# A change to a kernel

A Trainium2 kernel in Tile for eight cores. Each change is traced through the code before it is run; then its result is given, and at the end why.

## The inputs

From the reference program:

~~~python
kernel_name = 'mk_seq_postln_d1_jaxref_r8_f0b7d1'
~~~

The reference program's inputs, by name, type and shape, before any split over the cores:

~~~text
L0_attn_w: bfloat16 [16, 256, 128]
L0_attn_Wq: bfloat16 [128, 128]
L0_attn_Wk: bfloat16 [128, 128]
L0_attn_Wv: bfloat16 [128, 128]
L0_attn_Wr: bfloat16 [128, 128]
L0_attn_u_bias: bfloat16 [16, 8]
L0_attn_v_bias: bfloat16 [16, 8]
L0_ffn_Wg: bfloat16 [128, 8]
L0_ffn_bg: bfloat16 [8]
L0_ffn_W1: bfloat16 [8, 128, 512]
L0_ffn_b1: bfloat16 [8, 512]
L0_ffn_W2: bfloat16 [8, 512, 128]
L0_ffn_b2: bfloat16 [8, 128]
~~~

## The kernel

This version passes the check below.

~~~python
import numpy as np
import ml_dtypes
import concourse.tile as tile
import concourse.bass as bass
from concourse import mybir
from concourse.replica_groups import get_cc_xor_peer_info
BF = mybir.dt.bfloat16
F32 = mybir.dt.float32
ACT = mybir.ActivationFunctionType
ALU = mybir.AluOpType
AX = mybir.AxisListType
C = 16
A = 16
ML = 48
NB = C + 1
MW = ML + NB
TOFF = 240
TW = 496
def _r(pos):
    inv = 1.0 / 10000.0 ** (np.arange(0, 128, 2) / 128.0)
    pos = np.asarray(pos, dtype=np.float64)
    e = np.zeros((128, pos.size))
    e[0::2] = np.sin(inv[:, None] * pos)
    e[1::2] = np.cos(inv[:, None] * pos)
    return e
def _tables():
    tl = np.arange(-(256 - C), 0)
    tu = np.arange(C + 1, 256)
    SL = np.concatenate([_r(255 - c + tl) for c in range(C)], 0)
    SU = np.concatenate([_r(tu - c - 257) for c in range(C)], 0)
    VL = np.linalg.svd(SL, full_matrices=False)[2][:ML]
    VU = np.linalg.svd(SU, full_matrices=False)[2][:ML]
    BL = (SL @ VL.T).reshape(C, 128, ML)
    BU = (SU @ VU.T).reshape(C, 128, ML)
    coef = np.zeros((128, C, 2, MW))
    e = np.arange(NB)
    for c in range(C):
        coef[:, c, 0, :ML] = BL[c]
        coef[:, c, 0, ML:] = _r(255 - c + e) * (e <= c)
        coef[:, c, 1, :NB] = _r(e - c - 257) * (e >= c + 2)
        coef[:, c, 1, NB:] = BU[c]
    T = np.zeros((128, TW))
    T[:ML, tl + TOFF] = VL
    T[ML + e, e + TOFF] = 1.0
    T[MW + np.arange(ML)[:, None], tu[None, :] + TOFF] = VU
    T[MW + ML, :] = 1.0
    return coef.reshape(128, C * 2 * MW).astype(ml_dtypes.bfloat16), T.astype(ml_dtypes.bfloat16)
def input_shard_spec():
    return {"L0_attn_w": (("core_a", "core_b", "hbm"), None, None)}
def kernel(tc, ins, outs):
    nc = tc.nc
    x, out = ins["L0_attn_w"], outs[0]
    coef_np, T_np = _tables()
    ident_np = np.eye(128)
    hm_np = ((np.arange(128)[:, None] // 8) % 4 == np.arange(4)[None, :]).astype(np.float32)
    cst_np = np.concatenate([ident_np.astype(ml_dtypes.bfloat16), hm_np.view(ml_dtypes.bfloat16), T_np], 1)
    one_d = nc.inline_tensor(np.ones((1, 256), ml_dtypes.bfloat16), name="one_c")
    sel_d = nc.inline_tensor(np.repeat(np.eye(8), 128, axis=1).astype(ml_dtypes.bfloat16), name="sel_c")
    coef_d = nc.inline_tensor(coef_np, name="coef_c")
    cst_d = nc.inline_tensor(cst_np, name="cst_c")
    SC = float(1.0 / np.sqrt(8.0).astype(np.float32))
    with tc.sbuf_pool(name="cst", bufs=1) as cp, tc.sbuf_pool(name="wk", bufs=2) as wk, \
            tc.psum_pool(name="ps", bufs=3) as ps, tc.psum_pool(name="pm", bufs=2) as pm:
        xq = cp.tile([128, 2, 2, 128], BF, name="xq")
        xn = cp.tile([128, 4, 128], BF, name="xn")
        wn = cp.tile([128, 4, 128], BF, name="wn")
        cst = cp.tile([128, 136], BF, name="cst")
        TTt = cp.tile([128, TW], BF, name="TTt")
        coef = cp.tile([128, C * 2 * MW], BF, name="coef")
        uv = cp.tile([128, 2], BF, name="uv")
        nc.sync.dma_start(out=xq[:], in_=x.rearrange("b (p t) d -> p b t d", t=2))
        nc.scalar.dma_start(out=cst[:], in_=cst_d[:, 0:136])
        nc.gpsimd.dma_start(out=wn[:, 0, :], in_=ins["L0_attn_Wq"][:, :])
        nc.sync.dma_start(out=wn[:, 1, :], in_=ins["L0_attn_Wr"][:, :])
        nc.sync.dma_start(out=uv[:, 1:2], in_=ins["L0_attn_v_bias"].rearrange("h (d o) -> (h d) o", o=1))
        nc.gpsimd.dma_start(out=uv[:, 0:1], in_=ins["L0_attn_u_bias"].rearrange("h (d o) -> (h d) o", o=1))
        nc.scalar.preload_act_table_set("natural_log_exp_and_others")
        nc.sync.dma_start(out=coef[:, 0:16 * MW], in_=coef_d[:, 0:16 * MW])
        nc.sync.dma_start(out=wn[:, 2, :], in_=ins["L0_attn_Wk"][:, :])
        nc.sync.dma_start(out=wn[:, 3, :], in_=ins["L0_attn_Wv"][:, :])
        nc.sync.dma_start(out=coef[:, 16 * MW:32 * MW], in_=coef_d[:, 16 * MW:32 * MW])
        nc.sync.dma_start(out=TTt[:], in_=cst_d[:, 136:136 + TW])
        w1 = cp.tile([128, 8, 512], BF, name="w1")
        w1b = cp.tile([128, 8, 512], BF, name="w1b")
        w1p = cp.tile([128, 8, 512], BF, name="w1p")
        for e in range(0, 8, 2):
            nc.sync.dma_start(out=w1[:, e:e + 2, :], in_=ins["L0_ffn_W1"][e:e + 2].rearrange("e d f -> d e f"))
            nc.sync.dma_start(out=w1b[:, e:e + 2, :], in_=ins["L0_ffn_W1"][e:e + 2, 127:128, :].rearrange("e o f -> o e f").broadcast_to([128, 2, 512]))
        nc.sync.dma_start(out=w1p[127:128, :, :], in_=ins["L0_ffn_b1"].rearrange("(o e) f -> o e f", o=1))
        x1ms = [cp.tile([128, 256], BF, name=f"x1m{I}") for I in range(2)]
        for t in x1ms:
            nc.sync.dma_start(out=t[127:128, :], in_=one_d[:, :])
        nc.sync.dma_start(out=xn[:], in_=x.rearrange("b (n p) d -> p (b n) d", p=128))
        wg = cp.tile([128, 8], BF, name="wg")
        nc.sync.dma_start(out=wg[:], in_=ins["L0_ffn_Wg"][:, :])
        bg = cp.tile([128, 8], BF, name="bg")
        nc.sync.dma_start(out=bg[:], in_=ins["L0_ffn_bg"].rearrange("(o e) -> o e", o=1).broadcast_to([128, 8]))
        sel = cp.tile([8, 8, 128], BF, name="sel")
        nc.sync.dma_start(out=sel[:], in_=sel_d[:, :].rearrange("k (e m) -> k e m", e=8))
        w2 = cp.tile([128, 8, 4, 128], BF, name="w2")
        for e in range(8):
            nc.sync.dma_start(out=w2[:, e, :, :], in_=ins["L0_ffn_W2"][e].rearrange("(g f) d -> f g d", f=128))
        ident = cst[:, 0:128]
        hm = cst[:, 128:136].bitcast(F32)
        TT = TTt
        wz = cp.tile([128, 512], BF, name="wz")
        nc.vector.memset(wz[:], 0.0)
        def warm(bank, k):
            for _ in range(k):
                nc.tensor.matmul(bank, wz[:, 0:128], wz[:], start=True, stop=True)
        WT = cp.tile([128, 2 * C + 1, 128], BF, name="WT")
        nc.vector.memset(WT[:, :, MW:128], 0.0)
        WTf = WT[:].rearrange("p c m -> p (c m)")
        qxv = cp.tile([128, 4, 2, 258], BF, name="qxv")
        nc.vector.memset(qxv[:, :, :, 256:258], 0.0)
        vx = cp.tile([128, 4, 16, 9], BF, name="vx")
        nc.gpsimd.memset(vx[:, :, :, 8:9], 1.0)
        onec = cp.tile([128, 1], BF, name="onec")
        nc.gpsimd.memset(onec[:], 1.0)
        eps = cp.tile([128, 1], F32, name="eps")
        nc.gpsimd.memset(eps[:], 1e-5)
        mh = cp.tile([128, 2], F32, name="mh")
        nc.gpsimd.memset(mh[:], -0.5)
        b2 = cp.tile([128, 128], BF, name="b2")
        nc.gpsimd.memset(b2[:], 0.0)
        nc.sync.dma_start(out=b2[0:8, :], in_=ins["L0_ffn_b2"][:, :])
        xg = cp.tile([128, 8, 128], BF, name="xg")
        rzs = cp.tile([128, 2, 2, 16, 1], F32, name="rzs")
        gbs = [cp.tile([128, 2, 128], BF, name=f"gb{I}") for I in range(2)]
        for g in gbs:
            nc.gpsimd.memset(g[:], 0.0)
        ev = [cp.tile([128 if k == 0 else 64, 8, 256], BF, name=f"ev{k}") for k in range(3)]
        for t in ev:
            nc.gpsimd.memset(t[:], 0.0)
        order = tc.manual_schedule(engines={mybir.EngineType.PE, mybir.EngineType.Activation, mybir.EngineType.DVE})
        order.__enter__()
        pq = pm.tile([128, 512], F32, name="pq", tag="m")
        warm(pq[:], 5)
        xT = cp.tile([128, 512], BF, name="xT")
        for b in range(2):
            pt = ps.tile([128, 2, 1024], BF, name="pt", tag="s")
            for t in range(2):
                nc.tensor.transpose(pt[:, 0, t * 128:(t + 1) * 128], xq[:, b, t, :], ident)
            dst = xT[:, b * 256:(b + 1) * 256].rearrange("p (i t) -> p t i", t=2)
            src = pt[:, 0, 0:256].rearrange("p (t i) -> p t i", t=2)
            if b:
                nc.scalar.copy(dst, src)
            else:
                nc.vector.tensor_copy(dst, src)
        wT = cp.tile([128, 4, 128], BF, name="wT")
        pw = ps.tile([128, 2, 512], BF, name="pw", tag="s")
        for i in range(2):
            nc.tensor.transpose(pw[:, 0, i * 128:(i + 1) * 128], wn[:, i, :], ident)
        nc.vector.tensor_copy(wT[:, 0:2, :], pw[:, 0, 0:256].rearrange("p (a b) -> p a b", a=2))
        bT = cp.tile([128, 2], F32, name="bT")
        nc.vector.tensor_copy(bT[:], uv[:])
        n = 4 * MW
        def rel_mm(gp):
            pr = ps.tile([128, 2, 512], F32, name="pr", tag="s")
            for k in range(2):
                g = 2 * gp + k
                nc.tensor.matmul(pr[:, k, 0:n], wT[:, 1, :], coef[:, g * n:(g + 1) * n], start=True, stop=True)
            return pr
        def rel_out(gp, pr):
            dst = WT[:, 8 * gp:8 * gp + 8, 0:MW].rearrange("p (k l) m -> p k l m", k=2)
            nc.scalar.copy(dst, pr[:, :, 0:n].rearrange("p k (l m) -> p k l m", m=MW))
        nc.tensor.matmul(pq[:], wT[:, 0, :], xT[:], start=True, stop=True)
        pr0 = rel_mm(0)
        pr1 = rel_mm(1)
        pk = pm.tile([128, 512], F32, name="pk", tag="m")
        pw2 = pk[:].bitcast(BF)
        for i in range(2):
            nc.tensor.transpose(pw2[:, i * 128:(i + 1) * 128], wn[:, 2 + i, :], ident)
        qv = cp.tile([128, 512], BF, name="qv")
        nc.vector.tensor_scalar(qv[:], pq[:], bT[:, 1:2], None, ALU.add)
        rel_out(0, pr0)
        rel_out(1, pr1)
        nc.scalar.copy(wT[:, 2:4, :], pw2[:, 0:256].rearrange("p (a b) -> p a b", a=2))
        pr2 = rel_mm(2)
        rel_out(2, pr2)
        for s in range(4):
            nc.vector.tensor_scalar(qxv[:, s, :, 0:256], qv[:].rearrange("p (b i) -> p b i", b=2), hm[:, s:s + 1], None, ALU.mult)
        kT = cp.tile([128, 512], BF, name="kT")
        nc.tensor.matmul(pk[:], wT[:, 2, :], xT[:], start=True, stop=True)
        nc.scalar.copy(kT[:], pk[:])
        pr3 = rel_mm(3)
        rel_out(3, pr3)
        qu = cp.tile([128, 512], BF, name="qu")
        nc.vector.tensor_scalar(qu[:], pq[:], bT[:, 0:1], None, ALU.add)
        qxu = cp.tile([128, 4, 2, 256], BF, name="qxu")
        PH = cp.tile([128, A, 4, 8, C], BF, name="PH")
        qxf = qxv[:].rearrange("p s b i -> p (s b) i")
        def features(c4, wide, engs):
            if wide:
                t = [ps.tile([128, 2, 512], F32, name="pf", tag="s") for _ in range(2)]
                bank = [t[g // 2][:, g % 2, :] for g in range(4)]
            else:
                t = [ps.tile([128, 2, 512], F32, name="pf", tag="s")] + [pm.tile([128, 512], F32, name="pf1", tag="m") for _ in range(2)]
                bank = [t[0][:, 0, :], t[0][:, 1, :], t[1][:], t[2][:]]
            warm(bank[0], 1)
            for ci in range(4):
                c = 4 * c4 + ci
                for lu in range(2):
                    for g in range(4):
                        o = bank[g].rearrange("p (m k a) -> p m k a", k=4, a=16)[:, :, ci, :]
                        w0 = c * 256 + lu * (128 - ML)
                        nc.tensor.matmul(o, WTf[32 * g:32 * g + 32, w0:w0 + 128],
                                         qxf[32 * g:32 * g + 32, :, c + lu:c + lu + 241:16], start=(lu == 0), stop=(lu == 1))
            groups = [(0, 2, t[0]), (2, 4, t[1])] if wide else [(0, 2, t[0]), (2, 3, t[1]), (3, 4, t[2])]
            for k, (lo, hi, tt) in enumerate(groups):
                dst = PH[:, :, lo:hi, :, 4 * c4:4 * c4 + 4].rearrange("p a g m c -> p (g m) c a")
                if hi - lo == 2:
                    src = tt[:].rearrange("p g (m k a) -> p (g m) k a", k=4, a=16)
                else:
                    src = tt[:].rearrange("p (m k a) -> p m k a", k=4, a=16)
                if engs[k]:
                    nc.scalar.copy(dst, src)
                else:
                    nc.vector.tensor_copy(dst, src)
        features(0, True, (1, 0))
        features(1, False, (1, 0, 1))
        for s in range(4):
            eng = nc.vector if s < 2 else nc.gpsimd
            eng.tensor_scalar(qxu[:, s], qu[:].rearrange("p (b i) -> p b i", b=2), hm[:, s:s + 1], None, ALU.mult)
        features(2, True, (1, 0))
        features(3, False, (1, 0, 0))
        xnv = xn[:].rearrange("p (b n) d -> p b n d", b=2)
        Ps = [cp.tile([128, 2, 32, 128], BF, name=f"P{I}") for I in range(2)]
        og = [cp.tile([128, 2, 128] if k == 0 else [128, 1, 128], BF, name=f"og{k}") for k in range(3)]
        def scores(I, k, single=False, mid=None):
            Q, J = 2 * I + k // 2, k % 2
            h0 = (Q % 2) * 64
            if single:
                t = [ps.tile([128, 2, 512], F32, name="s", tag="s")] + [pm.tile([128, 512], F32, name="s1", tag="m") for _ in range(2)]
                bank = [t[0][:, 0, :], t[0][:, 1, :], t[1][:], t[2][:]]
            else:
                t = [ps.tile([128, 2, 512], F32, name="s", tag="s") for _ in range(2)]
                bank = [t[g // 2][:, g % 2, :] for g in range(4)]
            sv = [v.rearrange("p (m i) -> p m i", i=64) for v in bank]
            for b in range(2):
                for g in range(4):
                    o = sv[g].rearrange("p (s b) i -> p s b i", b=2)[:, :, b, :]
                    nc.tensor.matmul(o, kT[32 * g:32 * g + 32, b * 256 + J * 128:b * 256 + J * 128 + 128],
                                     qxu[32 * g:32 * g + 32, :, b, 64 * Q:64 * Q + 64], start=(b == 0), stop=False, skip_group_check=True)
            for gp in range(2):
                for ia in range(4):
                    a = 4 * Q + ia
                    off = 128 * J - 16 * a + TOFF
                    for g in (2 * gp, 2 * gp + 1):
                        nc.tensor.matmul(sv[g][:, :, ia * 16:ia * 16 + 16], TT[:, off:off + 128], PH[:, a, g, :, :],
                                         start=False, stop=(ia == 3), skip_group_check=True)
                if gp == 0 and mid:
                    mid()
                if gp and single:
                    for k in range(2):
                        nc.scalar.activation(Ps[I][:, J, 16 + k * 8:24 + k * 8, h0:h0 + 64], t[1 + k][:].rearrange("p (m i) -> p m i", i=64), ACT.Exp, scale=SC)
                else:
                    nc.scalar.activation(Ps[I][:, J, gp * 16:gp * 16 + 16, h0:h0 + 64], t[gp][:].rearrange("p g (m i) -> p (g m) i", i=64), ACT.Exp, scale=SC)
        def shifted_w1(k):
            nc.vector.tensor_tensor(w1p[0:127, 2 * k:2 * k + 2, :], w1[0:127, 2 * k:2 * k + 2, :], w1b[0:127, 2 * k:2 * k + 2, :], ALU.subtract)
        def rows_in_range():
            rf = rzs[:].rearrange("p i b h o -> p (i b h o)")
            ok = cp.tile([128, 64], F32, name="ok")
            nc.gpsimd.tensor_scalar(ok[:], rf, 1e-30, None, ALU.is_ge)
            ok2 = cp.tile([128, 64], F32, name="ok2")
            nc.gpsimd.tensor_scalar(ok2[:], rf, 1e9, None, ALU.is_le)
            okb = cp.tile([128, 64], BF, name="okb")
            nc.gpsimd.tensor_tensor(okb[:], ok[:], ok2[:], ALU.mult)
            pz = pm.tile([128, 64], F32, name="pz1", tag="m")
            nc.tensor.matmul(pz[0:1, :], onec[:], okb[:], start=True, stop=True)
            cnt = cp.tile([1, 1], F32, name="cnt")
            nc.vector.tensor_reduce(cnt[:], pz[0:1, :], AX.X, ALU.add)
            flag = cp.tile([1, 1], mybir.dt.int32, name="flag")
            nc.vector.tensor_scalar(flag[:], cnt[:], 9000.0, None, ALU.is_lt)
            return flag
        def row_max():
            MX = cp.tile([64, 2, 64], F32, name="MX")
            for a in range(A):
                pa = wk.tile([128, 4, 2, 4, C], BF, name="pa")
                for b in range(2):
                    nc.vector.tensor_copy(pa[:, :, b], PH[:, a, :, b::2, :])
                qa = wk.tile([128, 2, 4, C], BF, name="qa")
                for b in range(2):
                    nc.vector.tensor_copy(qa[:, b], qxu[:, :, b, 16 * a:16 * a + 16])
                for g in range(4):
                    pn = pm.tile([128, 2, 256], F32, name="pn", tag="m")
                    for b in range(2):
                        nc.tensor.matmul(pn[0:64, b, :], pa[:, g, b].rearrange("p s c -> p (s c)"), TT[:, TOFF - 16 * a:TOFF - 16 * a + 256], start=True, stop=False, skip_group_check=True)
                        nc.tensor.matmul(pn[0:64, b, :], qa[32 * g:32 * g + 32, b].rearrange("p s c -> p (s c)"), kT[32 * g:32 * g + 32, b * 256:b * 256 + 256],
                                         start=False, stop=True, skip_group_check=True)
                    nc.vector.tensor_reduce(MX[:, :, 4 * a + g], pn[0:64], AX.X, ALU.max)
            mxb = cp.tile([64, 128], BF, name="mxb")
            nc.vector.tensor_scalar(mxb[:], MX[:].rearrange("p b m -> p (b m)"), -1.0, None, ALU.mult)
            pt = pm.tile([128, 64], BF, name="ptm", tag="m")
            nc.tensor.transpose(pt[:], mxb[:], ident[0:64, 0:64])
            mT = cp.tile([128, 64], BF, name="mT")
            nc.vector.tensor_copy(mT[:], pt[:])
            for b in range(2):
                for s in range(4):
                    nc.sync.dma_start(out=PH[MW + ML:MW + ML + 1, :, :, 2 * s + b, :].rearrange("o a g c -> o (a g) c"),
                                      in_=mT[64 * b:64 * b + 64, 16 * s:16 * s + 16])
        class Half:
            def __init__(self, I):
                self.I = I
                self.hs = {}
                self.x1T = cp.tile([128, 256], BF, name=f"x1T{I}")
                self.gt = cp.tile([128, 2, 8], F32, name=f"gt{I}")
                self.acc = [cp.tile([128, 128], F32, name=f"acc{I}{b}") for b in range(2)]
            def attn(self, g):
                I = self.I
                if g == 0:
                    self.o = pm.tile([128, 2, 16, 9], F32, name="o", tag="m")
                o = self.o
                for s in range(4):
                    for b in range(2):
                        for J in range(2):
                            nc.tensor.matmul(o[:, b, 4 * g + s, :], Ps[I][:, J, g * 8 + s * 2 + b, :], vx[:, b * 2 + J, 4 * g + s, :], start=(J == 0), stop=(J == 1))
            def mix(self):
                I, o = self.I, self.o
                rz = rzs[:, I]
                nc.vector.reciprocal(rz, o[:, :, :, 8:9])
                y = wk.tile([128, 2, 128], F32, name="y")
                nc.vector.tensor_tensor(y[:].rearrange("p b (h d) -> p b h d", d=8), o[:, :, :, 0:8], rz.broadcast_to([128, 2, 16, 8]), ALU.mult)
                nc.vector.tensor_tensor(y[:], y[:], xnv[:, :, I, :], ALU.add)
                self.x1 = wk.tile([128, 2, 128], BF, name="x1")
                self.y = [y[:, b, :] for b in range(2)]
            def mix_apply(self):
                self.apply(self.x1, self.y)
            def stats(self, y, act=False):
                n = len(y)
                st = wk.tile([128, 2, 6], F32, name="st")
                self.mv = mv = wk.tile([128, 2, 2], F32, name="mv")
                self.rs = rs = wk.tile([128, 2], F32, name="rs")
                for b in range(n):
                    nc.vector.bn_stats(st[:, b, :], y[b])
                for b in range(n):
                    nc.vector.bn_aggr(mv[:, b, :], st[:, b, :])
                if act:
                    nc.scalar.activation(rs[:, 0:n], mv[:, 0:n, 1], ACT.Ln, bias=eps[:])
                    nc.scalar.activation(rs[:, 0:n], rs[:, 0:n], ACT.Exp, scale=-0.5)
                else:
                    nc.vector.tensor_scalar(rs[:, 0:n], mv[:, 0:n, 1], 1e-5, None, ALU.add)
                    nc.gpsimd.tensor_tensor(rs[:, 0:n], rs[:, 0:n], mh[:, 0:n], ALU.pow)
            def apply(self, dst, y):
                for b in range(len(y)):
                    nc.vector.tensor_scalar(dst[:, b, :], y[b], self.mv[:, b, 0:1], self.rs[:, b:b + 1], ALU.subtract, ALU.mult)
            def turn(self):
                self.x1m = x1ms[self.I]
                self.pt = ps.tile([128, 2, 512], F32, name="pt2", tag="s")
                pt = self.pt[:, 0, 0:128].bitcast(BF)
                for b in range(2):
                    nc.tensor.transpose(pt[:, b * 128:(b + 1) * 128], self.x1[:, b, :], ident)
                if self.I:
                    nc.vector.tensor_copy(self.x1T[:].rearrange("p (b t i) -> p b t i", t=2, b=2), pt.rearrange("p (b i t) -> p b t i", b=2, t=2))
                else:
                    nc.vector.tensor_copy(self.x1T[:].rearrange("p (t b i) -> p t b i", t=2, b=2), pt.rearrange("p (b i t) -> p t b i", b=2, t=2))
                nc.vector.tensor_copy(self.x1m[0:127, :], self.x1T[0:127, :])
            def logits(self):
                t = self.pt[:, 1, 0:16] if self.I else pm.tile([128, 16], F32, name="pl", tag="m")[:]
                pl = t.rearrange("p (b e) -> p b e", b=2)
                for b in range(2):
                    nc.tensor.matmul(pl[:, b, :], self.x1T[:, b * 128:(b + 1) * 128], wg[:], start=True, stop=True)
                lg = wk.tile([128, 2, 8], F32, name="lg")
                nc.vector.tensor_tensor(lg[:], pl, bg[:].unsqueeze(1).broadcast_to([128, 2, 8]), ALU.add)
                m8 = wk.tile([128, 2, 8], F32, name="m8")
                for b in range(2):
                    nc.vector.max(m8[:, b, :], lg[:, b, :])
                d = wk.tile([128, 2, 8], F32, name="d")
                nc.vector.tensor_tensor(d[:], lg[:], m8[:, :, 0:1].broadcast_to([128, 2, 8]), ALU.subtract)
                self.ex = wk.tile([128, 2, 8], F32, name="ex")
                nc.scalar.activation(self.ex[:], d[:], ACT.Exp)
                self.mk = wk.tile([128, 2, 8], F32, name="mk")
                nc.vector.tensor_tensor(self.mk[:], lg[:], m8[:, :, 1:2].broadcast_to([128, 2, 8]), ALU.is_ge)
            def gates(self):
                ex, mk = self.ex, self.mk
                self.gb = gb = gbs[self.I]
                sm = wk.tile([128, 2, 1], F32, name="sm")
                nc.vector.tensor_reduce(sm[:], ex[:], AX.X, ALU.add)
                nc.vector.reciprocal(sm[:], sm[:])
                nc.vector.tensor_tensor(mk[:], ex[:], mk[:], ALU.mult)
                nc.vector.tensor_tensor(self.gt[:], mk[:], sm[:].broadcast_to([128, 2, 8]), ALU.mult)
                nc.vector.tensor_copy(gb[:, :, 0:8], self.gt[:])
            def turn_gates(self):
                if self.I:
                    t = ps.tile([128, 2, 512], F32, name="pg", tag="s")
                    self.pg, self.pr = t[:, 0, 0:128].bitcast(BF), t[:, 1, 0:256].rearrange("p (b d) -> p b d", b=2)
                else:
                    t = pm.tile([128, 512], F32, name="pg", tag="m")
                    self.pg, self.pr = t[:, 0:128].bitcast(BF), t[:, 256:512].rearrange("p (b d) -> p b d", b=2)
                for b in range(2):
                    nc.tensor.transpose(self.pg[:, b * 128:(b + 1) * 128], self.gb[:, b, :], ident)
                self.gT = wk.tile([128, 256], BF, name="gT")
                nc.vector.tensor_copy(self.gT[:], self.pg)
            def start(self, o, b, stop):
                nc.tensor.matmul(o, self.x1T[:, b * 128:(b + 1) * 128], ident, start=True, stop=False, skip_group_check=not stop)
                nc.tensor.matmul(o, self.gT[:, b * 128:(b + 1) * 128], b2[:], start=False, stop=stop, skip_group_check=not stop)
            def init(self):
                for b in range(1 if self.I else 2):
                    self.start(self.pr[:, b, :], b, True)
                    nc.vector.tensor_copy(self.acc[b][:], self.pr[:, b, :])
            def scale(self):
                t = ps.tile([128, 8, 128], F32, name="bc", tag="s")
                for e in range(8):
                    nc.tensor.matmul(t[:, e, :], sel[:, e, :], self.gT[0:8, 128:256], start=True, stop=True)
                nc.vector.tensor_tensor(xg[:], t[:], self.x1m[:, 128:256].unsqueeze(1).broadcast_to([128, 8, 128]), ALU.mult)
            def up(self, n):
                hp = ps.tile([128, 8, 128], F32, name="hp", tag="s")
                if self.I:
                    for e in range(2):
                        for f in range(4):
                            src = xg[:, n % 4 * 2 + e, :] if n >= 4 else self.x1m[:, 0:128]
                            nc.tensor.matmul(hp[:, 4 * e + f, :], w1p[:, n % 4 * 2 + e, f * 128:(f + 1) * 128], src, start=True, stop=True)
                else:
                    for f in range(4):
                        nc.tensor.matmul(hp[:, 2 * f:2 * f + 2, :], w1p[:, n, f * 128:(f + 1) * 128], self.x1m[:], start=True, stop=True)
                hs = self.hs[n] if n in self.hs else wk.tile([128, 8, 128], BF, name="hs", bufs=6)
                nc.scalar.activation(hs[:], hp[:], ACT.Relu)
                self.hs[n] = hs
            def down(self, n):
                hs = self.hs.pop(n)
                if self.I and n >= 4:
                    if n == 4:
                        self.accp = pm.tile([128, 128], F32, name="accp", tag="m")
                        self.start(self.accp[:], 1, False)
                    for k in range(8):
                        nc.tensor.matmul(self.accp[:], hs[:, k, :], w2[:, n % 4 * 2 + k // 4, k % 4, :], start=False, stop=(n == 7 and k == 7), skip_group_check=True)
                    return
                yp = pm.tile([128, 2, 128], F32, name="yp", tag="m")
                for k in range(2):
                    e = n * 2 + k if self.I else n
                    for f in range(4):
                        nc.tensor.matmul(yp[:, k, :], hs[:, 4 * k + f if self.I else 2 * f + k, :], w2[:, e, f, :], start=(f == 0), stop=(f == 3))
                for k in range(2):
                    b, e = (0, n * 2 + k) if self.I else (k, n)
                    nc.vector.scalar_tensor_tensor(self.acc[b][:], yp[:, k, :], self.gt[:, b, e:e + 1], self.acc[b][:], ALU.mult, ALU.add)
        H0, H1 = Half(0), Half(1)
        for k in range(4):
            scores(0, k, k % 2 == 1)
            if k == 0:
                pv = pm.tile([128, 512], F32, name="pv", tag="m")
                for i in range(4):
                    nc.tensor.matmul(pv[:, i * 128:(i + 1) * 128], xT[:, i * 128:(i + 1) * 128], wT[:, 3, :], start=True, stop=True)
                nc.vector.tensor_copy(vx[:, :, :, 0:8], pv[:].rearrange("p (n h d) -> p n h d", n=4, d=8))
            shifted_w1(k)
        scores(1, 0)
        for g in range(4):
            H0.attn(g)
        H0.mix()
        H0.stats(H0.y)
        H0.mix_apply()
        scores(1, 1)
        scores(1, 2, True)
        scores(1, 3, mid=H0.turn)
        H0.up(0)
        H1.attn(0)
        H0.logits()
        H1.attn(1)
        H0.up(1)
        H0.gates()
        H1.attn(2)
        H0.up(2)
        H0.turn_gates()
        H1.attn(3)
        H0.init()
        H1.mix()
        H0.up(3)
        H0.down(0)
        H1.stats(H1.y)
        H0.up(4)
        H0.down(1)
        H0.up(5)
        H0.down(2)
        H1.mix_apply()
        H0.up(6)
        H0.down(3)
        H1.turn()
        H0.up(7)
        H0.down(4)
        H1.up(0)
        H1.logits()
        H0.down(5)
        flag = rows_in_range()
        H1.gates()
        H1.up(1)
        H0.down(6)
        H1.turn_gates()
        H0.down(7)
        H1.init()
        H1.up(2)
        H1.scale()
        def finish(k):
            y = [[H0.acc[0][:], H0.acc[1][:]], [H1.acc[0][:]], [H1.accp[:]] if k == 2 else None][k]
            H = H1 if k else H0
            H.stats(y, True)
            return lambda: H.apply(og[k], y)
        def redo():
            row_max()
            for I in range(2):
                for k in range(4):
                    scores(I, k)
            for H in (H0, H1):
                for g in range(4):
                    H.attn(g)
                H.mix()
                H.stats(H.y, True)
                H.mix_apply()
                H.turn()
                H.logits()
                H.gates()
                H.turn_gates()
                H.init()
                H.hs = {}
                if H is H0:
                    for n in range(8):
                        H0.up(n)
                        H0.down(n)
                    finish(0)()
            H1.scale()
            for n in range(3):
                H1.up(n)
            rest(False)
        def rest(first):
            for n in range(8):
                H1.down(n)
                if n + 3 < 8:
                    H1.up(n + 3)
                if n == 0 and first or n in (3, 7):
                    apply = finish((n + 1) // 4)
                if n == 1 and first or n in (4, 7):
                    apply()
        fv = nc.values_load(flag[0:1, 0:1], engines=[mybir.EngineType.PE, mybir.EngineType.Activation, mybir.EngineType.DVE, mybir.EngineType.SP], min_val=0, max_val=1)
        with tc.If(fv, preferred_fallthrough_block=False) as cond:
            hs = dict(H1.hs)
            redo()
            H1.hs = hs
        with cond.Else():
            rest(True)
        order.__exit__(None, None, None)
        ov = out.rearrange("(r b) (n i t) d -> n b i r (t d)", r=8, n=2, t=2)
        def send(cc, k):
            dst = ev[k]
            parts = [(dst[:], og[k][:].rearrange("p b d -> p (b d)"))] if k == 0 else \
                [(dst[:, :, 128 * t:128 * t + 128], og[k][64 * t:64 * t + 64, 0, :]) for t in range(2)]
            for arm in tc.SwitchCoreId([mybir.EngineType.Pool]):
                rank = arm.logical % 8
                if rank:
                    peer = get_cc_xor_peer_info(arm.logical, rank, node_id_4=arm.node_id_4)
                    for d, o in parts:
                        cc.remote_dma(d[:, rank, :], o, remote_sem=cc.sems[k],
                                      pid=peer.peer_pid, routing_id=peer.peer_routing_id, dma_engine_mask=peer.peer_dma_mask)
                else:
                    if k == 0:
                        cc.wait_entry_barrier(synchronizes=[])
                    total = 0
                    for r in range(1, 8):
                        total += bin(get_cc_xor_peer_info(arm.logical + r, r, node_id_4=arm.node_id_4).peer_dma_mask).count("1")
                    cc.wait_inc(cc.sems[k], total * len(parts), acquire=[dst[:]])
        def store(k):
            if k == 0:
                for b in range(2):
                    nc.sync.dma_start(out=ov[0, b, :, 0], in_=og[0][64 * b:64 * b + 64].rearrange("p t d -> p (t d)"))
                for b in range(2):
                    nc.sync.dma_start(out=ov[0, b, :, 1:8], in_=ev[0][64 * b:64 * b + 64, 1:8, :])
            else:
                for t in range(2):
                    nc.sync.dma_start(out=ov[1, k - 1, :, 0, 128 * t:128 * t + 128], in_=og[k][64 * t:64 * t + 64, 0, :])
                nc.sync.dma_start(out=ov[1, k - 1, :, 1:8], in_=ev[k][:, 1:8, :])
        with tc.collective(replica_groups=[list(range(8))], shared_outs=[t[:] for t in ev], sems=3) as cc:
            for k in range(3):
                send(cc, k)
                store(k)
~~~

## The check

Each version is built for the chip and then run in the instruction-level simulator with its race detector on. The run must end, and the outputs must be finite and agree with the reference within bounds. A version can fail by a data race, a semaphore race, a deadlock, NaN or inf, wrong values, a read of memory that it has not written, or a refusal by the build. The simulator fills memory that was never written with NaN and refuses most reads of bytes that still belong to an earlier tile. Tile gives a tile its slot at its first write; tiles of one tag take their slots in the order in which the code first writes them, while other ready work may be reordered; a deadlock over slots is found when the kernel is built. The race detector takes semaphore waits and drains, with what follows from them, as order. Queue order serves between TensorE's matmuls and transposes, except in the row-tile case below; on another engine it does not order a compute instruction's write after an earlier compute instruction's read, whatever the distance. It also counts as data races, when nothing orders them, two engines on one PSUM bank and 32-partition quadrant, reads included; two matmuls from different row tiles of one tiling mode into one bank and quadrant; and two Pool instructions in which different Q7 cores both read or both write the same 16 partitions, the cores being counted from each operand's start partition. A wait on an engine's compute instruction covers its earlier compute instructions. Most reads of SBUF or PSUM bytes last written under another tensor's name are refused, padding included.

## Change 1, to the kernel above

~~~diff
--- before.py
+++ after.py
@@ -271,7 +271,7 @@
             cnt = cp.tile([1, 1], F32, name="cnt")
             nc.vector.tensor_reduce(cnt[:], pz[0:1, :], AX.X, ALU.add)
             flag = cp.tile([1, 1], mybir.dt.int32, name="flag")
-            nc.vector.tensor_scalar(flag[:], cnt[:], 9000.0, None, ALU.is_lt)
+            nc.vector.tensor_scalar(flag[:], cnt[:], 8191.5, None, ALU.is_lt)
             return flag
         def row_max():
             MX = cp.tile([64, 2, 64], F32, name="MX")
~~~

### Trace

1. The diff has one hunk. In `rows_in_range`, the immediate of `nc.vector.tensor_scalar(flag[:], cnt[:], ..., ALU.is_lt)` goes from 9000.0 to 8191.5. It touches `flag`, a [1,1] int32, and through `fv` the branch taken at `tc.If(fv, ...)`. No shape, tag, bank or semaphore changes.

2. What values can `cnt` take? `okb` is [128, 64] of 0 or 1. The matmul with `onec` sums over 128 partitions into `pz[0:1, :]`, and `tensor_reduce` adds the 64 columns. All rows good gives 128 × 64 = 8192; one bad row gives 8191. Each column count is at most 128, and the sums are exact in fp32.
   - Old test: 8192 < 9000 is true, so the flag was always 1 and `redo()` always ran.
   - New test: 8192 < 8191.5 is false and 8191 < 8191.5 is true, so only a bad row selects `redo()`.

3. Is the instruction still legal? It has the same operands and dtypes, and 8191.5 is exact in fp32. The flag is 0 or 1, inside `min_val=0, max_val=1`. The build sees the same two bodies as before, so the slot layout does not move.

4. Which branch will run? `rz` is 1 over a sum of 256 exponentials, and good means 1e-30 to 1e9. Moderate scores pass easily; a bad row needs a sum above 1e30 or below 1e-9. The input scales are not printed, but moderate scores are the likely case. So `cond.Else()` with `rest(True)` runs, a body that the old constant never executed.

5. `rest(True)` is therefore walked with the Python state it finds. The If body is traced first, so `redo()` has already rebound attributes of `H1`. The code restores one: `hs = dict(H1.hs)` ... `H1.hs = hs`. Trip n=0: `H1.down(0)` pops the `hs` written by `H1.up(0)` before the branch. It reads `self.gt` and `self.acc[0]`, which are `cp` tiles made once in `__init__`, written by `gates` and `init` before the branch. `up(3)` reads `self.x1m` and `w1p`, both persistent. These are sound.

6. Does `finish(0)` at n=0 rely on stale state? `stats` makes new `st`, `mv` and `rs` and writes them inside the Else body; `apply` at n=1 reads those. `H0.acc` is complete after `H0.down(7)`. Closed by `self.mv = mv = wk.tile(...)`. At n=3 `finish(1)` reads `H1.acc[0]`, which has received downs 0 to 3.

7. Trip n=1: `up(4)` takes `xg[:, 0, :]`, written by `H1.scale()` before the branch; `xg` is a single `cp` tile. Three `hs` tiles stay live across the branch and bufs is 6, so `redo()` has three to work in. No fault here.

8. Trip n=4: `self.accp` is allocated afresh, then `self.start(self.accp[:], 1, False)` runs. Its first matmul reads `self.x1T`, persistent. Its second reads `self.gT[:, 128:256]`. Which tile is that? `turn_gates` does `self.gT = wk.tile([128, 256], BF, name="gT")` at every call. `redo()` calls `H.turn_gates()` for H1, and nothing puts the earlier object back. So in the Else body `self.gT` names the tile created in `redo()`.

9. Who writes that tile when the Else body runs? Its only writer is `nc.vector.tensor_copy(self.gT[:], self.pg)` inside the If body, which is skipped. `gT` has bufs=2, and four tiles of the tag exist: H0 and H1 before the branch, H0 and H1 in `redo()`. The fourth lies over a slot whose last bytes were written under an earlier `gT`. If that is H1's slot the numbers happen to be right; if H0's, the gates are wrong. Either way the read goes through a tile whose own write never took place, which the check refuses as bytes of an earlier tile.

10. Could the old run have shown this? No. In `redo()` the same `start` call follows its own `turn_gates`, so writer and reader were both executed.

11. Remaining trips 5 to 7: `accp` accumulates eight matmuls per trip, stops at n=7, k=7, and `finish(2)` reads it. The order is consistent, and the stores after the join read `og[k]`, written by either body.

12. Weighing: the constant itself is right, but it opens the Else path, where H1's `gT` refers to the If body's tile. The expected first failure is the `self.gT` read at n=4 as stale-tile data. Passing remains possible if the drawn rows fall out of range, or if ownership of a recycled slot is not told apart.

Verdict before the run: it reads memory that it has not written, or goes out of bounds (chance of passing: 36 in 100).

### Result

The version read memory that it had not written, or went out of bounds.

~~~text
concourse.bass_interp.WorkerFailure: Worker process crashed during simulation: 1 (exit code 1), 2 (exit code 1), 3 (exit code 1), 4 (exit code 1), 5 (exit code 1), 6 (exit code 1), 7 (exit code 1), 8 (exit code 1)
Worker 1 raised RuntimeError: Attempt to read data for sbuf tensor gT_2195 (id: 166) accessed memory that's potentially conflicting with
- gT_1045 (line 392, id: 95)
(The other workers' errors are in this exception's `raised`, and on stderr.)
~~~

## Trying a fix

Steps 8 and 9 found it: the Else body's `start` reads the `gT` that only `redo()` writes. That fits `gT_2195`, the tile read, and `gT_1045`, made at line 392, whose bytes it meets. One lasting tile per half needs no restore and no recycled slot.

~~~diff
--- before.py
+++ after.py
@@ -307,4 +307,5 @@
                 self.gt = cp.tile([128, 2, 8], F32, name=f"gt{I}")
                 self.acc = [cp.tile([128, 128], F32, name=f"acc{I}{b}") for b in range(2)]
+                self.gT = cp.tile([128, 256], BF, name=f"gT{I}")
             def attn(self, g):
                 I = self.I
@@ -390,5 +391,4 @@
                 for b in range(2):
                     nc.tensor.transpose(self.pg[:, b * 128:(b + 1) * 128], self.gb[:, b, :], ident)
-                self.gT = wk.tile([128, 256], BF, name="gT")
                 nc.vector.tensor_copy(self.gT[:], self.pg)
             def start(self, o, b, stop):
~~~

Both bodies now name the same `gT1`, which the first `H1.turn_gates()` writes before the branch, so the read at n=4 finds written bytes. Two `cp` tiles of 512 bytes per partition replace two `wk` slots of 512, so space is unchanged. Other values read across the branch are `cp` tiles or the restored `hs`. The remaining risk is a second fault in the rest of the Else path, which had not run to its end. Chance of passing: 88 in 100.

The patched version passed the check.

The run confirms that `gT` was the fault and that the Else path then runs to its end with outputs within bounds; the patched version was not run on a chip, and the pass does not show whose gates the old slot held. The patch cures the fault and keeps 8191.5. It gives up the rotation of `gT` over two `wk` slots: `redo()` rewrites each half's own tile. No other place needs mending.

## Why change 1 failed

Tracing a body rebinds Python attributes whether or not that body runs, and only `hs` was put back. A tile read in one body of a runtime branch must be written before the branch or in that same body. Until the change the flag was always 1, so the Else body never ran.

On a chip the slot holds H0's or H1's earlier gates. Only the former gives wrong numbers, and the message does not say which tile `gT_1045` is, so harm is not settled (not run).

The trace in hindsight. Steps 8 and 9 decided it. The recount of four `gT` tiles over two slots, 128 × 64 = 8192 and three live `hs` tiles of six holds. Step 4 rested on a guess, since the input scales are not printed; the result settles that the Else body ran. Step 12's doubt whether ownership of a recycled slot would be told apart is settled too: the message names two `gT` tiles. The patched version bears out steps 5 to 7 and 11, which found the rest of the Else body sound. Which half's slot the fourth tile took stays open.

To carry over. When a change makes a runtime branch take a body that never ran before, check each tile-holding attribute that tracing the other body rebinds and that this body then reads. It must be restored, be one tile written before the branch, or be written anew in this body before the read, as `mv` and `rs` are.
